# A change to a kernel

A Trainium2 kernel in raw Bass. Each change is traced through the code before it is run; then its result is given, and at the end why.

## The inputs

From the reference program:

~~~python
kernel_name = 'mk_xattn_ffn_d2_seqx_r2_418c9f'
~~~

The reference program's inputs, by name, type and shape:

~~~text
x: float32 [8, 100, 512]
ctx_1024: float32 [8, 722, 512]
L0_xattn_q_w: float32 [512, 512]
L0_xattn_q_b: float32 [512]
L0_xattn_k_w: float32 [512, 512]
L0_xattn_k_b: float32 [512]
L0_xattn_v_w: float32 [512, 512]
L0_xattn_v_b: float32 [512]
L0_xattn_o_w: float32 [512, 512]
L0_xattn_o_b: float32 [512]
L0_ffn_gamma: float32 [512]
L0_ffn_beta: float32 [512]
L0_ffn_Wg: float32 [8, 512]
L0_ffn_bg: float32 [8]
L0_ffn_W1: float32 [8, 2048, 512]
L0_ffn_b1: float32 [8, 2048]
L0_ffn_W2: float32 [8, 512, 2048]
L0_ffn_b2: float32 [8, 512]
L1_xattn_ln_g: float32 [512]
L1_xattn_ln_b: float32 [512]
L1_xattn_Wq: float32 [512, 1024]
L1_xattn_Wkv: float32 [512, 2048]
L1_xattn_Wm: float32 [512, 1024]
L1_xattn_Wo: float32 [1024, 512]
L1_xattn_bo: float32 [512]
L1_ffn_w_router: float32 [8, 512]
L1_ffn_w_gate: float32 [8, 1024, 512]
L1_ffn_w_up: float32 [8, 1024, 512]
L1_ffn_w_down: float32 [8, 512, 1024]
L1_ffn_ln_gamma: float32 [512]
L1_ffn_ln_beta: float32 [512]
~~~

## The kernel

This version passes the check below. Parts that the changes do not touch are left out, as marked.

~~~python
from contextlib import ExitStack
import numpy as np
import concourse.bass as bass
from concourse import mybir
F32 = mybir.dt.float32
F32R = mybir.dt.float32r
I32 = mybir.dt.int32
U32 = mybir.dt.uint32
ALU = mybir.AluOpType
ACT = mybir.ActivationFunctionType
AX = mybir.AxisListType.X
B, T, D, S = 8, 100, 512, 722
DC = D // 128
# ... lines 14 to 19 left out
INNER = H1 * HD1
IC = INNER // 128
# ... lines 22 to 26 left out
class Steps:
    def __init__(self, eng, sem, first=0):
        self.eng, self.sem, self.first, self.n = eng, sem, first, 0
# ... lines 30 to 32 left out
    def settle(self):
        self.eng.wait_ge(self.sem, self.first + self.n)
# ... lines 35 to 60 left out
def after(eng, sem, n):
    if type(n) is not int or n > 0:
        eng.wait_ge(sem, n)
# ... lines 64 to 79 left out
def attention_0(k):
    nc, a, ps = k.nc, k.a, k.ps
    with ExitStack() as c:
# ... lines 83 to 88 left out
        wv, wo = ([k.sb(c, f"a0_{n}_{part}", [128, DC, D], F32R) for part in ("hi", "lo")] for n in ("wv", "wo"))
# ... lines 90 to 117 left out
        names = "xn t xT q qs kk ks ch cl v vs s nm e p y yh ys o os".split()
# ... lines 119 to 126 left out
        def over_batches(loop, head, step, tail):
            head()
            with loop(0, B // 2 - 1) as i:
                step(2 * i + 1, 1, False)
                step(2 * i + 2, 0, False)
            step(B - 1, 1, True)
            tail(B - 1, 1)
        with nc.Block() as block:
            @block.sync
            def _(sp):
                for b in range(B):
                    sp.dma_start(k.x[:, b, :], a["x"][b]).then_inc(x_in[b >= FIRST], 16)
                def weights(n):
                    sp.dma_start(w[n][:], a[n + "_w"].rearrange("(c p) n -> p c n", p=128)).then_inc(w_in[n], 16)
                def load(b, u):
                    sp.wait_ge(m["v"], done_before(b))
                    src = a["ctxT"][bass.ds(b, 1)].rearrange("b (c p) s -> p (b c) s", p=128)
                    sp.dma_start(ctxT[u][:], src[:, :, 0:T]).then_inc(ctx_in[u], 16)
                sp.dma_start(qb[:], a["q_b"]).then_inc(b_in[0], 16)
                sp.dma_start(kb[:], a["k_b"]).then_inc(b_in[0], 16)
                weights("q")
                load(0, 0)
                weights("k")
                load(1, 1)
                weights("v")
                sp.dma_start(vb[:], a["v_b"].partition_broadcast(T)).then_inc(b_in[1], 16)
                weights("o")
                sp.dma_start(ob[:], a["o_b"].partition_broadcast(T)).then_inc(b_in[1], 16)
                with sp.Fori(1, B // 2) as i:
                    load(2 * i, 0)
                    load(2 * i + 1, 1)
            @block.gpsimd
            def _(pool):
                pool.memset(k.ident[:], 0.0).then_inc(made, 1)
                pool.memset(mask[:], 0.0).then_inc(made, 1)
                pool.memset(k.nhalf[:], -0.5).then_inc(made, 1)
                pool.wait_ge(made, 3)
                pool.affine_select(out=k.ident[:], in_=k.ident[:], compare_op=ALU.not_equal, fill=1.0,
                                   base=0, pattern=[[-1, 128]], channel_multiplier=1).then_inc(made, 1)
                pool.affine_select(out=mask[:], in_=mask[:], compare_op=ALU.is_ge, fill=NEG,
                                   base=0, pattern=[[-1, T]], channel_multiplier=1).then_inc(made, 1)
                root(k, pool, rs[:, 0:FIRST], va, ri, 1)
                root(k, pool, rs[:, FIRST:B], va, ri, 2)
                for u in range(2):
                    pool.memset(kD[u][:], 0.0).then_inc(kd_zero, 1)
                pool.memset(zero[:], 0.0).then_inc(zmade, 1)
                pool.wait_ge(zmade, 1)
                for t, n in ((k.rows, PASSES + 1), (k.outs, PASSES)):
                    for r in range(n):
                        pool.dma_start(t[CAP * r:CAP * (r + 1)].rearrange("(p s) d -> p (s d)", p=128),
                                       zero[:]).then_inc(zeroed, 16)
                pool.wait_ge(zeroed, 16 * (2 * PASSES + 1))
            @block.tensor
            def _(pe):
                for n in "t q kk v s y o".split():
# ... lines 182 to 197 left out
                def projections(b, u, first=False):
# ... lines 199 to 221 left out
                    pe.wait_ge(m["cl"], done(b))
# ... lines 223 to 270 left out
                def step(n, u, last):
                    projections(n, u)
                    turn_probabilities(n - 1, 1 - u, False)
                    scores(n, u, 0)
                    attended(n - 1, 1 - u, False)
                    scores(n, u, 1)
                    if not last:
                        turn(n + 1, 1 - u)
                    output(n - 1, 1 - u, False)
# ... lines 280 to 283 left out
                over_batches(pe.Fori, head, step, tail)
            @block.vector
            def _(dve):
                for n in "xn xT qs ks cl vs nm p ys os".split():
# ... lines 288 to 296 left out
                def normalise_rows(b, u):
                    dve.wait_ge(m["t"], done_before(b))
                    nc.vector.tensor_scalar(xn[u][:], at(k.x, b), at(mv, b)[:, 0:1], rs[:, bass.ds(b, 1)],
                                            ALU.subtract, ALU.mult).then_inc(m["xn"], 1)
# ... lines 301 to 319 left out
                def weights_low(n, part, name):
                    dve.wait_ge(wh_done, n)
                    nc.vector.tensor_tensor(part[1][:], w[name][:], part[0][:].bitcast(F32), ALU.subtract)\
                        .then_inc(wl_done, 1)
                def context_low(b, u):
                    dve.wait_ge(m["ch"], done(b))
                    nc.vector.tensor_tensor(ctxS[u][1][:], ctxT[u][:], ctxS[u][0][:].bitcast(F32), ALU.subtract)\
                        .then_inc(m["cl"], 1)
                def attended_low(b, u):
                    dve.wait_ge(m["yh"], done(b))
                    nc.vector.tensor_tensor(yT[u][1][:].rearrange("p c t -> p (c t)"), ps[:, 4, 0:DC * T],
                                            yT[u][0][:].rearrange("p c t -> p (c t)").bitcast(F32), ALU.subtract)\
# ... lines 332 to 375 left out
                def step(n, u, last):
                    own = Steps(dve, own_v, HEAD + STEP * (n - 1))
                    queries(n, u)
                    normalise(n - 1, 1 - u, own)
                    keys(n, u)
                    values(n, u)
                    if not last:
                        normalise_rows(n + 1, 1 - u)
                        context_low(n + 1, 1 - u)
                    attended_low(n - 1, 1 - u)
                    highest(n, u, own, last)
                    add_output(n - 1, own)
                    assert own.n == STEP
# ... lines 389 to 393 left out
                over_batches(dve.Fori, head, step, tail)
            @block.scalar
            def _(act):
                act.sem_inc(m["e"], AHEAD)
                act.sem_inc(m["yh"], AHEAD)
                act.sem_inc(m["ch"], AHEAD)
# ... lines 400 to 407 left out
                def copy_turned(b, u):
                    act.wait_ge(m["y"], done_before(b))
                    for g in range(4):
                        act.wait_ge(pt, 4 * b + g + 1)
                        nc.scalar.copy(PT[u][:, 4 * g:4 * g + 4, :].rearrange("p h t -> p (h t)"),
# ... lines 413 to 415 left out
                    nc.scalar.copy(yT[u][0][:].rearrange("p c t -> p (c t)"), ps[:, 4, 0:DC * T])\
                        .then_inc(m["yh"], 1)
                def context_high(b, u):
                    act.wait_ge(ctx_in[u], 8 * (b - u) + 16)
                    nc.scalar.copy(ctxS[u][0][:], ctxT[u][:]).then_inc(m["ch"], 1)
                def head():
                    context_high(0, 0)
                    context_high(1, 1)
                    for name, part in (("v", wv), ("o", wo)):
                        act.wait_ge(w_in[name], 16)
                        nc.scalar.copy(part[0][:], w[name][:]).then_inc(wh_done, 1)
                    exponents(0, 0)
                def step(n, u, last):
                    if not last:
                        context_high(n + 1, 1 - u)
                    copy_turned(n - 1, 1 - u)
                    exponents(n, u)
                over_batches(act.Fori, head, step, copy_turned)
def route(k, layer, rows):
    nc, a, ps = k.nc, k.a, k.ps
    L = f"r{layer}_"
    with ExitStack() as c:
# ... lines 438 to 453 left out
        before = k.sb(c, L + "before", [T, B + 1, E])
# ... lines 455 to 469 left out
        with nc.Block() as block:
            @block.sync
            def _(sp):
                sp.dma_start(wg[:], a[f"Wg{layer}"].rearrange("(c p) e -> p c e", p=128)).then_inc(w_in, 16)
                if layer == 0:
                    sp.dma_start(gam[:], a["gam0"]).then_inc(w_in, 16)
                    sp.dma_start(bet[:], a["bet0"]).then_inc(w_in, 16)
                    sp.dma_start(bg[:], a["bg0"].partition_broadcast(T)).then_inc(w_in, 16)
            @block.gpsimd
            def _(pool):
# ... lines 480 to 502 left out
            @block.tensor
            def _(pe):
                for b in range(B):
                    pe.wait_ge(norm, b + 1)
                    if b >= 4:
                        pe.wait_ge(x_done[b % 2], b // 2 - 1)
                    for cc in range(DC):
                        mm = nc.tensor.transpose(ps[:, b % 4, T * cc:T * cc + T],
                                                 rows[:, b, 128 * cc:128 * cc + 128], k.ident[0:T, 0:T])
                    mm.then_inc(t_done, 1)
                pe.wait_ge(w_in, 64 if layer == 0 else 16)
                for b in range(B):
                    pe.wait_ge(x_done[b % 2], b // 2 + 1)
                    for cc in range(DC):
                        mm = nc.tensor.matmul(ps[0:T, 4, E * b:E * b + E], xT[:, b, cc, :], wg[:, cc, :],
                                              start=cc == 0, stop=cc == DC - 1)
                mm.then_inc(lg, 1)
                pe.wait_ge(sel_r, 1)
                pe.wait_ge(made, 4)
                flat = sel[:].rearrange("p b e -> p (b e)")
                nc.tensor.matmul(ps[0:T, 5, 0:B * E], upper[:], flat, start=True, stop=True)
                nc.tensor.matmul(ps[0:T, 6, 0:B * E], ones[:], flat, start=True, stop=True).then_inc(cnt, 1)
            @block.vector
            def _(dve):
# ... lines 527 to 532 left out
                for b in range(B):
                    nc.vector.tensor_scalar(rows[:, b, :], k.x[:, b, :], mv[:, b, 0:1], scale[:, b:b + 1],
                                            ALU.subtract, ALU.mult).then_inc(norm, 1)
# ... lines 536 to 546 left out
                if layer == 0:
# ... lines 548 to 551 left out
                    for b in range(B):
                        own.note(nc.vector.tensor_scalar(k.x[:, b, :], k.x[:, b, :], rs[:, b:b + 1], mv[:, b, 0:1],
                                                         ALU.mult, ALU.subtract))
# ... lines 555 to 557 left out
                if layer == 0:
                    own.link(nc.vector.tensor_tensor(pr[:], logits, bg[:].unsqueeze(1).broadcast_to([T, B, E]), ALU.add))
                    own.link(nc.vector.tensor_reduce(sm[:], pr[:], AX, ALU.max))
                    nc.vector.tensor_tensor(pr[:], pr[:], bc(sm[:], E), ALU.subtract).then_inc(ex, 1)
# ... lines 562 to 584 left out
                else:
                    nc.vector.tensor_tensor(sm[:], m1[:, 1, :], m1[:, 0, :], ALU.subtract).then_inc(ex, 1)
# ... lines 587 to 613 left out
            @block.scalar
            def _(act):
                if layer == 0:
                    act.wait_ge(w_in, 64)
                for b in range(0, B, 2):
                    act.wait_ge(t_done, b + 1)
                    if layer == 0:
                        for cc in range(DC):
                            ins = nc.scalar.activation(xT[:, b, cc, :], ps[:, b % 4, T * cc:T * cc + T], ACT.Identity,
                                                       bias=bet[:, cc:cc + 1], scale=gam[:, cc:cc + 1])
                    else:
                        ins = nc.scalar.copy(xT[:, b].rearrange("p c t -> p (c t)"), ps[:, b % 4, 0:DC * T])
                    ins.then_inc(x_done[0], 1)
                act.wait_ge(ex, 1)
                if layer == 0:
                    nc.scalar.activation(pr[:], pr[:], ACT.Exp).then_inc(exd, 1)
                else:
                    nc.scalar.activation(sm[:], sm[:], ACT.Exp).then_inc(exd, 1)
def experts(k, layer, rows_in, s1=None):
    nc, a, ps = k.nc, k.a, k.ps
    L = f"e{layer}_"
# ... lines 635 to 644 left out
    with ExitStack() as c:
        raw = [k.sb(c, f"{L}raw{q}", [128, 4, 512]) for q in range(RAW)]
        hi = [[k.sb(c, f"{L}hi{u}_{n}", [128, 4, 512], F32R) for n in range(CH)] for u in range(2)]
        lo = [[k.sb(c, f"{L}lo{u}_{n}", [128, 4, 512], F32R) for n in range(CH)] for u in range(2)]
# ... lines 649 to 677 left out
        with nc.Block() as block:
            @block.sync
            def _(sp):
# ... lines 681 to 702 left out
                with sp.Fori(0, n) as j:
# ... lines 704 to 707 left out
                if s1 is not None:
# ... lines 709 to 713 left out
            @block.gpsimd
            def _(pool):
                for b in range(B):
                    for j in range(2):
                        pool.indirect_dma_start(out=k.rows[:, :],
                                                out_offset=bass.IndirectOffsetOnAxis(ap=k.slot[:, j, b:b + 1], axis=0),
                                                in_=rows_in[:, b, :], in_offset=None).then_inc(scattered, 16)
                n = pool.value_load(last, min_val=LEAST, max_val=PASSES)
                pool.sem_inc(y_free, 1)
                with pool.Fori(0, n) as j:
                    pool.wait_ge(y_v, j + 2)
                    pool.wait_ge(y_a, j + 2)
                    pool.dma_start(k.outs[bass.ds(j * CAP, CAP), :].rearrange("(s p) d -> p s d", p=128), y[:])\
                        .then_inc(y_out, 16)
                    pool.wait_ge(y_out, j * 16 + 16)
                    pool.sem_inc(y_free, 1)
            @block.tensor
            def _(pe):
# ... lines 732 to 745 left out
                with pe.Fori(0, n) as j:
# ... lines 747 to 780 left out
            @block.vector
            def _(dve):
# ... lines 783 to 792 left out
                def low(j, g, i):
                    q = g * CH + i
                    dve.wait_ge(hi_done, Q * j + q + 1)
                    nc.vector.tensor_tensor(lo[g % 2][i][:], raw[q % RAW][:], hi[g % 2][i][:].bitcast(F32), ALU.subtract)\
# ... lines 797 to 807 left out
                def rows_low(j):
                    dve.wait_ge(xh_done, j + 1)
                    nc.vector.tensor_tensor(xl[:], xf[:], xh[:].bitcast(F32), ALU.subtract).then_inc(xl_done, 1)
# ... lines 811 to 816 left out
                with dve.Fori(0, n) as j:
                    for kb in range(NB):
# ... lines 819 to 826 left out
                        nc.vector.tensor_tensor(hl[kb % 4][:], hf[kb % 4][:], hh[kb % 4][:].bitcast(F32),
                                                ALU.subtract).then_inc(h_done, 1)
# ... lines 829 to 838 left out
            @block.scalar
            def _(act):
# ... lines 841 to 848 left out
                def high(j, g, i):
# ... lines 850 to 852 left out
                    nc.scalar.copy(hi[g % 2][i][:], raw[q % RAW][:]).then_inc(hi_done, 1)
                def rows(j):
                    act.wait_ge(t_done, j + 2)
                    act.wait_ge(xl_done, j + 1)
                    if gated:
                        ins = nc.scalar.copy(xf[:, :, 128:256], ps[:, 7, :].rearrange("p (c t) -> p c t", c=DC))
# ... lines 859 to 863 left out
                def rows_high(j):
# ... lines 865 to 867 left out
                    nc.scalar.copy(xh[:], xf[:]).then_inc(xh_done, 1)
# ... lines 869 to 874 left out
                with act.Fori(0, n) as j:
# ... lines 876 to 894 left out
                    nc.scalar.copy(y[:, 1, :], ps[:, 5, :]).then_inc(y_a, 1)
def combine(k, layer):
    nc, a, ps = k.nc, k.a, k.ps
    L = f"c{layer}_"
    EARLY = B - 2
    with ExitStack() as c:
# ... lines 901 to 916 left out
        with nc.Block() as block:
            @block.sync
            def _(sp):
                if layer == 0:
                    sp.dma_start(y[T:T + E, 1], a["b2"].unsqueeze(1).broadcast_to([E, B, D])).then_inc(c_in, 16)
                else:
                    sp.dma_start(lg[:], a["gam1"].partition_broadcast(T)).then_inc(c_in, 16)
                    sp.dma_start(lb[:], a["bet1"].partition_broadcast(T)).then_inc(c_in, 16)
                    for b in range(B):
                        sp.wait_ge(fin, b + 1)
                        sp.dma_start(a["out"][b], k.x[:, b, :]).then_inc(stored, 16)
                    sp.wait_ge(stored, 16 * B)
            @block.gpsimd
            def _(pool):
                for b in range(B):
                    for j in range(2):
                        pool.indirect_dma_start(out=y[0:T, j, b, :], out_offset=None, in_=k.outs[:, :],
                                                in_offset=bass.IndirectOffsetOnAxis(ap=k.slot[:, j, b:b + 1], axis=0))\
                            .then_inc(y_in[b], 16)
                if layer == 1:
                    root(k, pool, rs[:, 0:EARLY], va, ri, 1)
                    root(k, pool, rs[:, EARLY:B], va, ri, 2)
            @block.tensor
            def _(pe):
                if layer == 0:
                    for b in range(B):
                        pe.wait_ge(dr, b + 1)
                        mm = nc.tensor.transpose(ps[0:T + E, b // 4, T * (b % 4):T * (b % 4) + T], dg[:, 1, b, :],
                                                 k.ident[0:T, 0:T])
                    mm.then_inc(wt, 1)
                    pe.wait_ge(wc, 1)
                    pe.wait_ge(c_in, 16)
                for b in range(B):
                    pe.wait_ge(dr, b + 1)
                    pe.wait_ge(y_in[b], 32)
                    nc.tensor.matmul(ps[0:T, b, :], dg[:, 0, b, 0:T], y[0:T, 0, b, :], start=True, stop=False)
                    second = (dT[:, b, :], y[:, 1, b, :]) if layer == 0 else (dg[:, 1, b, 0:T], y[0:T, 1, b, :])
                    nc.tensor.matmul(ps[0:T, b, :], *second, start=False, stop=True).then_inc(added, 1)
            @block.vector
            def _(dve):
# ... lines 957 to 978 left out
                else:
# ... lines 980 to 982 left out
                    for part in (slice(0, EARLY), slice(EARLY, B)):
                        for b in range(B)[part]:
# ... lines 985 to 987 left out
                            own.note(nc.vector.scalar_tensor_tensor(out=z[:, b, :], in0=ps[0:T, b, :],
                                                                    scalar=mv[:, b, 0:1], in1=lg[:],
                                                                    op0=ALU.subtract, op1=ALU.mult))
# ... lines 991 to 996 left out
class Attention1:
    AHEAD = 2
    def __init__(self, k, ctx):
        nc = k.nc
        self.q = nc.dram_tensor("own_q", (B, 128, IC, T), F32, kind="Internal").ap()
        self.kk = nc.dram_tensor("own_k", (B, 128, IC, T), F32, kind="Internal").ap()
        self.v = nc.dram_tensor("own_v", (B, T, INNER), F32, kind="Internal").ap()
        self.wo = k.sb(ctx, "a1_wo", [128, IC, D])
        self.gam = k.sb(ctx, "a1_gam", [128, DC])
        self.bet = k.sb(ctx, "a1_bet", [128, DC])
    def context_weights(self, k, ctx):
        self.wm = [k.sb(ctx, f"a1_wm{n}", [128, DC, INNER], F32R) for n in range(2)]
        self.craw = [k.sb(ctx, f"a1_craw{u}", [128, S]) for u in range(2)]
# ... lines 1010 to 1016 left out
def project(k, s1):
    nc, a, ps = k.nc, k.a, k.ps
    N = 4 * T
    with ExitStack() as c:
        CHUNKS = 8
        later = [k.sb(c, f"p_raw{n}", [128, DC, 512]) for n in range(4)]
        raw = [s1.ahead(n) if n < s1.AHEAD else later[n % 4][:] for n in range(CHUNKS)]
# ... lines 1024 to 1040 left out
        pj, st_a, st_v = k.sem("p_projected"), k.sem("p_staged_act"), k.sem("p_staged_dve")
# ... lines 1042 to 1047 left out
        with nc.Block() as block:
            @block.sync
            def _(sp):
                sp.sem_inc(st_free, 2)
                for n in range(s1.AHEAD, CHUNKS):
                    if n >= s1.AHEAD + 4:
                        sp.wait_ge(lo_done, n - 3)
                    sp.dma_start(raw[n], s1.chunk(a, n)).then_inc(w_in[n], 16)
                for cc in range(2):
                    sp.dma_start(s1.craw[cc][:], a["ctxT"][0, 128 * cc:128 * cc + 128, :]).then_inc(ctx_in, 16)
                sp.wait_ge(ctx_in, 32)
            @block.gpsimd
            def _(pool):
                root(k, pool, rs[:], va, ri, 1)
                for t, n in ((s1.q, 0), (s1.kk, 1)):
                    for i in range(2):
                        for half in range(2):
                            g = 4 * n + 2 * i + half
                            pool.wait_ge(st_a, 2 * g + 2 + 2)
                            pool.wait_ge(st_v, 2 * g + 2 + 2)
                            pool.dma_start(out_of(t, i, half), stage[half][:].rearrange("p b m t -> p b (m t)"))\
                                .then_inc(st_out, 16)
                            pool.wait_ge(st_out, 16 * (g + 1))
                            pool.sem_inc(st_free, 1)
                for n in range(2):
                    for b in range(B):
                        u = b % 2
                        pool.wait_ge(v_st[u], 4 * n + b // 2 + 1)
                        pool.dma_start(s1.v[b][:, 512 * n:512 * n + 512], vst[u][:]).then_inc(v_out[u], 16)
                for u in range(2):
                    pool.wait_ge(v_out[u], 16 * B)
            @block.tensor
            def _(pe):
                pe.sem_inc(pj, 8)
# ... lines 1082 to 1092 left out
                for t in range(2):
                    for i in range(2):
                        pe.wait_ge(lo_done, 2 * t + i + 1)
                        for half in range(2):
                            if t == 0 and i == 0:
                                pe.wait_ge(xl_r, 4 * half + 4)
                            for m in range(4):
# ... lines 1100 to 1107 left out
                                mm.then_inc(pj, 1)
                                if t == 0 and job < 3:
                                    turn(5 + job)
                for n in range(2):
                    pe.wait_ge(lo_done, 4 + n + 1)
                    for b in range(B):
# ... lines 1114 to 1122 left out
                        mm.then_inc(pj, 1)
            def staged_v(eng, copy, u):
                def run(n):
                    for b in range(u, B, 2):
                        eng.wait_ge(pj, 8 + 32 + 8 * n + b + 1)
                        if 4 * n + b // 2 >= 1:
                            eng.wait_ge(v_out[u], 16 * (4 * n + b // 2))
                        copy(vst[u][:], ps[0:T, b % 4, :]).then_inc(v_st[u], 1)
                return run
            @block.vector
            def _(dve):
# ... lines 1134 to 1136 left out
                def low_of(n, dst, top):
                    dve.wait_ge(hi_done, n + 1)
                    nc.vector.tensor_tensor(dst, raw[n],
                                            top.bitcast(F32), ALU.subtract).then_inc(lo_done, 1)
# ... lines 1141 to 1146 left out
                def rows_low(b):
                    dve.wait_ge(xh_r, b + 1)
                    nc.vector.tensor_tensor(xl[:, :, T * b:T * b + T], xf[:, :, T * b:T * b + T],
                                            xh[:, :, T * b:T * b + T].bitcast(F32), ALU.subtract).then_inc(xl_r, 1)
# ... lines 1151 to 1156 left out
                for b in range(B):
                    if b >= 2:
                        dve.wait_ge(t_done, b - 1)
                    nc.vector.tensor_scalar(xn[b % 2][:], k.x[:, b, :], mv[:, b, 0:1], rs[:, b:b + 1],
                                            ALU.subtract, ALU.mult).then_inc(xn_r, 1)
# ... lines 1162 to 1168 left out
                for t in range(2):
                    for i in range(2):
                        for half in range(2):
                            dve.wait_ge(st_free, 4 * t + 2 * i + half + 1)
                            for m in (1, 3):
                                job = 8 * i + 4 * half + m
                                dve.wait_ge(pj, 16 * t + job + 8 + 1)
# ... lines 1176 to 1189 left out
            @block.scalar
            def _(act):
                act.sem_inc(st_a, 2)
                nc.scalar.copy(hi[0][:], raw[0]).then_inc(hi_done, 1)
                for b in range(B):
# ... lines 1195 to 1201 left out
                    nc.scalar.copy(xh[:, :, T * b:T * b + T], xf[:, :, T * b:T * b + T]).then_inc(xh_r, 1)
                def high(n, dst):
                    if n >= s1.AHEAD:
                        act.wait_ge(w_in[n], 16)
                    nc.scalar.copy(dst, raw[n]).then_inc(hi_done, 1)
                for t in range(2):
                    for i in range(2):
                        for half in range(2):
                            act.wait_ge(st_free, 4 * t + 2 * i + half + 1)
                            for m in (0, 2):
                                job = 8 * i + 4 * half + m
                                act.wait_ge(pj, 16 * t + job + 8 + 1)
                                nc.scalar.activation(stage[half][:, :, m, :], ps[:, m, 0:N].rearrange("p (b t) -> p b t", t=T),
                                                     ACT.Identity, scale=scale[t]).then_inc(st_a, 1)
                            if half == 0:
                                if i == 0:
                                    act.wait_ge(pj, 16 * t + 8)
                                    high(2 * t + 1, hi[1][:])
                                else:
                                    act.wait_ge(pj, 16 * t + 16)
                                    high(2 * t + 2, hi[0][:])
                run = staged_v(act, nc.scalar.copy, 0)
                act.wait_ge(pj, 8 + 32)
                high(5, hi[1][:])
                high(6, s1.wm[0][:, :, 0:512])
                run(0)
                high(7, s1.wm[0][:, :, 512:1024])
                run(1)
def attend(k, s1):
    nc, a, ps = k.nc, k.a, k.ps
    HALF = [(0, 362), (362, S - 362)]
    WIDE = [(0, 512), (512, KEYS - 512)]
    SLOTS = 4
    PAIRS = B * IC
    OUTPUT_AT = 1
    SPLIT_AT = {2 + cc: cc for cc in range(DC)}
    LOAD_AT = {0: (0, 1), 1: (2,), 2: (3,)}
    with ExitStack() as c:
        craw = s1.craw + [k.sb(c, f"a1_craw{u}", [128, S]) for u in range(2, DC)]
        ch = [k.sb(c, f"a1_ch{u}", [128, DC, S], F32R) for u in range(2)]
        cl = [k.sb(c, f"a1_cl{u}", [128, DC, S], F32R) for u in range(2)]
        q = [k.sb(c, f"a1_q{u}", [128, T]) for u in range(SLOTS)]
        kT = [k.sb(c, f"a1_kT{u}", [128, KEYS]) for u in range(SLOTS)]
        v = [k.sb(c, f"a1_v{u}", [128, len(KB1), 128]) for u in range(SLOTS)]
        P = [k.sb(c, f"a1_P{u}", [T, KEYS]) for u in range(4)]
        PT = [k.sb(c, f"a1_PT{u}", [128, len(KB1), T]) for u in range(4)]
        yT = [k.sb(c, f"a1_yT{u}", [128, IC, T]) for u in range(2)]
        bo = k.sb(c, "a1_bo", [T, D])
        nmax = k.sb(c, "a1_nmax", [T, H1])
        sums = k.sb(c, "a1_sums", [T, H1])
        rinv = k.sb(c, "a1_rinv", [T, H1])
        craw_in = [k.sem(f"a1_craw_in{cc}") for cc in range(DC)]
        ch_done, cl_done = k.sem("a1_ch_done"), k.sem("a1_cl_done")
        qk_in = [k.sem(f"a1_qk_in{s}") for s in range(SLOTS)]
        v_in = [k.sem(f"a1_v_in{s}") for s in range(SLOTS)]
        pj, k_a, k_v = k.sem("a1_projected"), k.sem("a1_keys_act"), k.sem("a1_keys_dve")
        vt, v_done = k.sem("a1_values_turned"), k.sem("a1_values_copied")
        sc, nm, ex = k.sem("a1_scores"), k.sem("a1_max"), k.sem("a1_exp")
        ri, pn, pt = k.sem("a1_rinv"), k.sem("a1_prob"), k.sem("a1_prob_turned")
        pt_a, pt_v = k.sem("a1_probT0_act"), k.sem("a1_probT1_dve")
        yd, ys = k.sem("a1_y"), k.sem("a1_yT_ready")
        o_in = k.sem("a1_o_in")
        od, os_, own_v = k.sem("a1_o"), k.sem("a1_added"), k.sem("a1_dve_own")
        def two_banks(n):
            return ps[:, n:n + 2, :].rearrange("p a n -> p (a n)")
        def over_steps(eng, step):
            def batch(b, u):
                for m in range(IC):
                    step(b, u, m)
            batch(0, 0)
            with eng.Fori(0, (B - 2) // 2) as i:
                batch(2 * i + 1, 1)
                batch(2 * i + 2, 0)
            batch(B - 1, 1)
        def exists(p):
            return type(p) is not int or 0 <= p < PAIRS
        def later(b):
            return type(b) is not int or b < B - 1
        with nc.Block() as block:
            @block.sync
            def _(sp):
                def context(b, cc):
                    after(sp, cl_done, DC * (b - 1) + cc + 1)
                    sp.dma_start(craw[cc][:], a["ctxT"][bass.ds(b, 1), 128 * cc:128 * cc + 128, :]
                                 .rearrange("b p s -> p (b s)")).then_inc(craw_in[cc], 16)
                def own(b, m):
                    b, m = b + m // IC, m % IC
                    p, s = IC * b + m, m % SLOTS
                    if not exists(p):
                        return
                    after(sp, sc, p - SLOTS + 1)
                    sp.dma_start(q[s][:], s1.q[bass.ds(b, 1), :, m, :].rearrange("b p t -> p (b t)"))\
                        .then_inc(qk_in[s], 16)
                    sp.dma_start(kT[s][:, 0:T], s1.kk[bass.ds(b, 1), :, m, :].rearrange("b p t -> p (b t)"))\
                        .then_inc(qk_in[s], 16)
                    after(sp, yd, p - SLOTS + 1)
                    sp.dma_start(v[s][0:T, 0, :], s1.v[bass.ds(b, 1), :, 128 * m:128 * m + 128]
                                 .rearrange("b t n -> t (b n)")).then_inc(v_in[s], 16)
                for cc in range(2):
                    sp.sem_inc(craw_in[cc], 16)
                for cc in range(2, DC):
                    context(0, cc)
                for m in range(SLOTS - 1):
                    own(0, m)
                sp.dma_start(s1.wo[:], a["Wo"].rearrange("(c p) n -> p c n", p=128)).then_inc(o_in, 16)
                sp.dma_start(bo[:], a["bo"].partition_broadcast(T)).then_inc(o_in, 16)
                def step(b, u, m):
                    if m in LOAD_AT and later(b):
                        for cc in LOAD_AT[m]:
                            context(b + 1, cc)
                    own(b, m + SLOTS - 1)
                over_steps(sp, step)
            @block.tensor
            def _(pe):
                def memory(p, b, u, m, half, first=False):
                    if half == 0:
                        after(pe, k_a, p)
                        after(pe, ys, p - 3)
                    else:
                        after(pe, k_v, p)
                    start, wide = HALF[half]
                    for cc in range(DC):
                        if m == 0 and half == 0:
                            pe.wait_ge(cl_done, DC * b + cc + 1)
                        cut = slice(128 * m, 128 * m + 128)
                        for t, (w, x) in enumerate(((s1.wm[0], ch[u]), (s1.wm[0], cl[u]), (s1.wm[1], ch[u]))):
                            mm = nc.tensor.matmul(ps[:, 6 + half, 0:wide], w[:, cc, cut], x[:, cc, start:start + wide],
                                                  start=cc == 0 and t == 0, stop=cc == DC - 1 and t == 2)
                    mm.then_inc(pj, 1)
                def memory_ahead(b, u, m, half):
                    if exists(IC * b + m + 2):
                        if m + 2 < IC:
                            memory(IC * b + m + 2, b, u, m + 2, half)
                        else:
                            memory(IC * b + m + 2, b + 1, 1 - u, m + 2 - IC, half)
                def turn_values(p, m):
                    pe.wait_ge(k_a, p + 1)
                    pe.wait_ge(k_v, p + 1)
                    if exists(p - 2):
                        pe.wait_ge(pt_v, p - 1)
                    else:
                        after(pe, v_done, p)
                    for nb, (first, size) in enumerate(MB):
                        mm = nc.tensor.transpose(ps[0:size, 4 + nb // 4, 128 * (nb % 4):128 * (nb % 4) + 128],
                                                 kT[m % SLOTS][:, first:first + size], k.ident[:])
                    mm.then_inc(vt, 1)
                def scores(p, b, m):
                    s = m % SLOTS
                    pe.wait_ge(qk_in[s], 32 * (2 * b + m // SLOTS + 1))
                    pe.wait_ge(k_a, p + 1)
                    pe.wait_ge(k_v, p + 1)
                    after(pe, ex, 2 * p)
                    for f, (first, wide) in enumerate(WIDE):
                        for two in range(2):
                            r = slice(HD1 * two, HD1 * two + HD1)
                            mm = nc.tensor.matmul(ps[0:T, 2 * two + f, 0:wide], q[s][r, :],
                                                  kT[s][r, first:first + wide], start=True, stop=True)
                    mm.then_inc(sc, 1)
                def turn(p, m, two):
                    pe.wait_ge(pn, 2 * p + two + 1)
                    if two == 0:
                        after(pe, v_done, p + 2 if exists(p + 1) else p + 1)
# ... lines 1364 to 1379 left out
                    for n, (first, size) in enumerate(KB1):
                        for two in range(2):
                            mm = nc.tensor.matmul(ps[HD1 * two:HD1 * two + HD1, 6, 384:384 + T],
                                                  v[s][0:size, n, HD1 * two:HD1 * two + HD1],
                                                  PT[(2 * m + two) % 4][0:size, n, :],
                                                  start=n == 0, stop=n == len(KB1) - 1)
                    mm.then_inc(yd, 1)
                def output(b, u):
                    pe.wait_ge(ys, IC * (b + 1))
                    if later(b):
                        pe.wait_ge(k_v, IC * (b + 1) + OUTPUT_AT + 3)
                    for j in range(IC):
                        mm = nc.tensor.matmul(ps[0:T, 7, :], yT[u][:, j, :], s1.wo[:, j, :],
                                              start=j == 0, stop=j == IC - 1)
                    mm.then_inc(od, 1)
                def back(b, m):
                    return (b, m - 1) if m >= 1 else (b - 1, IC - 1)
                def step(b, u, m):
                    p = IC * b + m
                    scores(p, b, m)
                    prev = exists(p - 1)
                    if prev:
                        turn(p - 1, back(b, m)[1], 0)
                    memory_ahead(b, u, m, 0)
                    if prev:
                        turn(p - 1, back(b, m)[1], 1)
                    if m == OUTPUT_AT + 1:
                        after(pe, os_, b)
                    memory_ahead(b, u, m, 1)
                    if exists(p + 1):
                        turn_values(p + 1, (m + 1) % IC)
                    if prev:
                        attended(p - 1, *back(b, m))
                    if m == OUTPUT_AT and exists(p - IC):
                        output(b - 1, 1 - u)
                for half in range(2):
                    memory(0, 0, 0, 0, half)
                for half in range(2):
                    memory(1, 0, 0, 1, half)
                turn_values(0, 0)
                pe.wait_ge(o_in, 32)
                over_steps(pe, step)
                for two in range(2):
                    turn(PAIRS - 1, IC - 1, two)
                attended(PAIRS - 1, B - 1, IC - 1)
                output(B - 1, 1)
            @block.vector
            def _(dve):
                def split(b, u, cc):
                    dve.wait_ge(ch_done, DC * b + cc + 1)
                    nc.vector.tensor_tensor(cl[u][:, cc, :], craw[cc][:], ch[u][:, cc, :].bitcast(F32), ALU.subtract)\
                        .then_inc(cl_done, 1)
                def keys(p, m):
                    dve.wait_ge(pj, 2 * p + 2)
                    start, wide = HALF[1]
                    nc.vector.tensor_copy(kT[m % SLOTS][:, T + start:T + start + wide], ps[:, 7, 0:wide])\
                        .then_inc(k_v, 1)
                def highest(p, m, two):
                    h = 2 * m + two
                    dve.wait_ge(sc, p + 1)
                    nc.vector.tensor_reduce(nmax[:, h:h + 1], two_banks(2 * two)[0:T, 0:KEYS], AX, ALU.max, negate=True)\
                        .then_inc(nm, 1)
                def normalise(p, m, two):
                    h = 2 * m + two
                    dve.wait_ge(ex, 2 * p + two + 1)
                    nc.vector.reciprocal(rinv[:, h:h + 1], sums[:, h:h + 1]).then_inc(ri, 1)
                    dve.wait_ge(ri, 2 * p + two + 1)
                    nc.vector.tensor_scalar(P[h % 4][:], P[h % 4][:], rinv[:, h:h + 1], None, ALU.mult)\
                        .then_inc(pn, 1)
                def turned(p, m):
                    dve.wait_ge(pt, 2 * p + 2)
                    to = PT[(2 * m + 1) % 4]
                    nc.vector.tensor_copy(to[:, 0:5, :].rearrange("p n t -> p (n t)"), ps[:, 4, 0:5 * T])
                    nc.vector.tensor_copy(to[:, 5:7, :].rearrange("p n t -> p (n t)"), ps[:, 5, 0:2 * T])\
                        .then_inc(pt_v, 1)
                def add_output(b):
                    xb = at(k.x, b)
                    dve.wait_ge(od, b + 1)
                    nc.vector.tensor_tensor(xb, xb, ps[0:T, 7, :], ALU.add).then_inc(os_, 1)
                    dve.wait_ge(os_, b + 1)
                    nc.vector.tensor_tensor(xb, xb, bo[:], ALU.add).then_inc(own_v, 1)
                    dve.wait_ge(own_v, b + 1)
                    nc.vector.bn_stats(at(k.st, b), xb)
                def step(b, u, m):
                    p = IC * b + m
                    highest(p, m, 0)
                    highest(p, m, 1)
                    normalise(p, m, 0)
                    if exists(p - 1):
                        turned(p - 1, (m - 1) % IC)
                    normalise(p, m, 1)
                    if exists(p + 2):
                        keys(p + 2, (m + 2) % IC)
                    if m in SPLIT_AT and later(b):
                        split(b + 1, 1 - u, SPLIT_AT[m])
                    if m == OUTPUT_AT and exists(p - IC):
                        add_output(b - 1)
                for cc in range(DC):
                    split(0, 0, cc)
                for m in range(2):
                    keys(m, m)
                over_steps(dve, step)
                turned(PAIRS - 1, IC - 1)
                add_output(B - 1)
            @block.scalar
            def _(act):
                def split(b, u, cc):
                    act.wait_ge(craw_in[cc], 16 * b + 16)
                    nc.scalar.copy(ch[u][:, cc, :], craw[cc][:]).then_inc(ch_done, 1)
                def keys(p, m):
                    act.wait_ge(pj, 2 * p + 1)
                    start, wide = HALF[0]
                    nc.scalar.copy(kT[m % SLOTS][:, T + start:T + start + wide], ps[:, 6, 0:wide]).then_inc(k_a, 1)
                def exponent(p, m, two):
                    h = 2 * m + two
                    act.wait_ge(nm, 2 * p + two + 1)
                    nc.scalar.activation(P[h % 4][:], two_banks(2 * two)[0:T, 0:KEYS], ACT.Exp, bias=nmax[:, h:h + 1],
                                         accum_out=sums[:, h:h + 1]).then_inc(ex, 1)
                def turned(p, m):
                    act.wait_ge(pt, 2 * p + 1)
                    to = PT[2 * m % 4]
                    nc.scalar.copy(to[:, 0:5, :].rearrange("p n t -> p (n t)"), ps[:, 4, 0:5 * T])
                    nc.scalar.copy(to[:, 5:7, :].rearrange("p n t -> p (n t)"), ps[:, 5, 0:2 * T]).then_inc(pt_a, 1)
                def values(p, m):
                    act.wait_ge(vt, p + 1)
                    to = v[m % SLOTS]
                    nc.scalar.copy(to[:, 1:5, :].rearrange("p n d -> p (n d)"), ps[:, 4, :])
                    nc.scalar.copy(to[:, 5:7, :].rearrange("p n d -> p (n d)"), ps[:, 5, 0:256]).then_inc(v_done, 1)
                def attended(p, u, m):
                    act.wait_ge(yd, p + 1)
                    nc.scalar.copy(yT[u][:, m, :], ps[:, 6, 384:384 + T]).then_inc(ys, 1)
                def step(b, u, m):
                    p = IC * b + m
                    if exists(p - 1):
                        turned(p - 1, (m - 1) % IC)
                    exponent(p, m, 0)
                    exponent(p, m, 1)
                    if exists(p + 2):
                        keys(p + 2, (m + 2) % IC)
                    if exists(p + 1):
                        values(p + 1, (m + 1) % IC)
                    if exists(p - 1):
                        attended(p - 1, u if m >= 1 else 1 - u, (m - 1) % IC)
                    if m in SPLIT_AT and later(b):
                        split(b + 1, 1 - u, SPLIT_AT[m])
                for cc in range(DC):
                    split(0, 0, cc)
                for m in range(2):
                    keys(m, m)
                values(0, 0)
                over_steps(act, step)
                turned(PAIRS - 1, IC - 1)
                attended(PAIRS - 1, 1, IC - 1)
def build(nc, a):
    with ExitStack() as ctx:
        k = Core(nc, ctx, a)
        def routed(layer, s1=None):
            with ExitStack() as c:
                rows = k.sb(c, f"rows{layer}", [T, B, D])
                route(k, layer, rows)
                k.end_stage()
                experts(k, layer, rows, s1)
                k.end_stage()
        attention_0(k)
        k.end_stage()
        with ExitStack() as shared:
            s1 = Attention1(k, shared)
            routed(0, s1)
            combine(k, 0)
            k.end_stage()
            s1.context_weights(k, shared)
            for stage in (project, attend):
                stage(k, s1)
                k.end_stage()
        routed(1)
        combine(k, 1)
        k.end_stage()
def lay_out(i):
    g = {n: np.asarray(v) for n, v in i.items()}
    def chunks_in(w, fg):
        return w.reshape(E, fg, 512, DC, 128).transpose(0, 1, 4, 3, 2).reshape(E * fg, 128, DC, 512)
    def chunks_out(w, fg):
        return w.reshape(E, D, fg, 4, 128).transpose(0, 2, 4, 3, 1).reshape(E * fg, 128, 4, D)
    def column(b):
        return b.reshape(-1, 128).T
    p0, p1, q0, q1 = "L0_xattn_", "L1_xattn_", "L0_ffn_", "L1_ffn_"
    return {k_: np.ascontiguousarray(v) for k_, v in {
        "x": g["x"], "ctxT": g["ctx_1024"].transpose(0, 2, 1),
        "q_w": g[p0 + "q_w"], "k_w": g[p0 + "k_w"], "v_w": g[p0 + "v_w"], "o_w": g[p0 + "o_w"],
        "q_b": column(g[p0 + "q_b"]), "k_b": column(g[p0 + "k_b"]), "v_b": g[p0 + "v_b"], "o_b": g[p0 + "o_b"],
        "gam0": column(g[q0 + "gamma"]), "bet0": column(g[q0 + "beta"]),
        "Wg0": g[q0 + "Wg"].T, "bg0": g[q0 + "bg"],
        "w1": chunks_in(g[q0 + "W1"], 4), "b1": g[q0 + "b1"].reshape(E * 16, 128).T,
        "wout0": chunks_out(g[q0 + "W2"], 4), "b2": g[q0 + "b2"],
        "ln_g": column(g[p1 + "ln_g"]), "ln_b": column(g[p1 + "ln_b"]),
# ... lines 1575 to 1588 left out
~~~

## The check

Each version is built for the chip and then run in the instruction-level simulator with its race detector on. The run must end, and the outputs must be finite and agree with the reference within bounds. A version can fail by a data race, a semaphore race, a deadlock, NaN or inf, wrong values, a read of memory that it has not written, or a refusal by the build. The simulator fills memory that was never written with NaN and refuses most reads of bytes that still belong to an earlier tile. The race detector takes semaphore waits and drains, with what follows from them, as order. Queue order serves between TensorE's matmuls and transposes, except in the row-tile case below; on another engine it does not order a compute instruction's write after an earlier compute instruction's read, whatever the distance. It also counts as data races, when nothing orders them, two engines on one PSUM bank and 32-partition quadrant, reads included; two matmuls from different row tiles of one tiling mode into one bank and quadrant; and two Pool instructions in which different Q7 cores both read or both write the same 16 partitions, the cores being counted from each operand's start partition. A wait on an engine's compute instruction covers its earlier compute instructions. Most reads of SBUF or PSUM bytes last written under another tensor's name are refused, padding included.

## Change 1, to the kernel above

~~~diff
--- before.py
+++ after.py
@@ -1311,6 +1311,21 @@
                             context(b + 1, cc)
                     own(b, m + SLOTS - 1)
                 over_steps(sp, step)
+            @block.gpsimd
+            def _(pool):
+                def split(b, u, cc):
+                    pool.wait_ge(craw_in[cc], 16 * b + 16)
+                    after(pool, pj, 2 * IC * (b - 1))
+                    if type(b) is int and b == 1:
+                        pool.wait_ge(ch_done, DC)
+                    pool.tensor_copy(ch[u][:, cc, :], craw[cc][:]).then_inc(ch_done, 1)
+                    pool.wait_ge(ch_done, DC * b + cc + 1)
+                    pool.tensor_tensor(cl[u][:, cc, :], craw[cc][:], ch[u][:, cc, :].bitcast(F32), ALU.subtract)\
+                        .then_inc(cl_done, 1)
+                def step(b, u, m):
+                    if m in SPLIT_AT and later(b):
+                        split(b + 1, 1 - u, SPLIT_AT[m])
+                over_steps(pool, step)
             @block.tensor
             def _(pe):
                 def memory(p, b, u, m, half, first=False):
@@ -1425,9 +1440,9 @@
                 output(B - 1, 1)
             @block.vector
             def _(dve):
-                def split(b, u, cc):
-                    dve.wait_ge(ch_done, DC * b + cc + 1)
-                    nc.vector.tensor_tensor(cl[u][:, cc, :], craw[cc][:], ch[u][:, cc, :].bitcast(F32), ALU.subtract)\
+                def split(cc):
+                    dve.wait_ge(ch_done, cc + 1)
+                    nc.vector.tensor_tensor(cl[0][:, cc, :], craw[cc][:], ch[0][:, cc, :].bitcast(F32), ALU.subtract)\
                         .then_inc(cl_done, 1)
                 def keys(p, m):
                     dve.wait_ge(pj, 2 * p + 2)
@@ -1470,12 +1485,10 @@
                     normalise(p, m, 1)
                     if exists(p + 2):
                         keys(p + 2, (m + 2) % IC)
-                    if m in SPLIT_AT and later(b):
-                        split(b + 1, 1 - u, SPLIT_AT[m])
                     if m == OUTPUT_AT and exists(p - IC):
                         add_output(b - 1)
                 for cc in range(DC):
-                    split(0, 0, cc)
+                    split(cc)
                 for m in range(2):
                     keys(m, m)
                 over_steps(dve, step)
@@ -1483,9 +1496,9 @@
                 add_output(B - 1)
             @block.scalar
             def _(act):
-                def split(b, u, cc):
-                    act.wait_ge(craw_in[cc], 16 * b + 16)
-                    nc.scalar.copy(ch[u][:, cc, :], craw[cc][:]).then_inc(ch_done, 1)
+                def split(cc):
+                    act.wait_ge(craw_in[cc], 16)
+                    nc.scalar.copy(ch[0][:, cc, :], craw[cc][:]).then_inc(ch_done, 1)
                 def keys(p, m):
                     act.wait_ge(pj, 2 * p + 1)
                     start, wide = HALF[0]
@@ -1520,10 +1533,8 @@
                         values(p + 1, (m + 1) % IC)
                     if exists(p - 1):
                         attended(p - 1, u if m >= 1 else 1 - u, (m - 1) % IC)
-                    if m in SPLIT_AT and later(b):
-                        split(b + 1, 1 - u, SPLIT_AT[m])
                 for cc in range(DC):
-                    split(0, 0, cc)
+                    split(cc)
                 for m in range(2):
                     keys(m, m)
                 values(0, 0)
~~~

### Trace

**1. Hunks, in order.**
- Hunk 1 adds a `gpsimd` program to `attend`. Its `split` waits on `craw_in[cc]`, `pj` and `ch_done`, copies `craw[cc]` to `ch[u][:, cc, :]`, and subtracts into `cl[u][:, cc, :]`. It increments `ch_done` and `cl_done`, for batches 1 to 7.
- Hunk 2 narrows the DVE `split` to batch 0: it reads `craw[cc]` and `ch[0]`, writes `cl[0]`, increments `cl_done`.
- Hunk 3 removes the DVE in-loop split; the prologue call becomes `split(cc)`.
- Hunk 4 narrows the ACT `split` to batch 0: it writes `ch[0]` and increments `ch_done`.
- Hunk 5 removes the ACT in-loop split and changes its prologue call.

`ch_done` and `cl_done` now each have two incrementing engines. No buffer is added.

**2. Operand legality on Pool.** `pool.tensor_copy(ch[u][:, cc, :], craw[cc][:])` and the `tensor_tensor` use SBUF tensors only, `[128, 722]`, four bytes per element. GpSimd lacks PSUM access, and no PSUM operand appears. The copy's output is F32R, the same dtype the ACT copy wrote. The Trainium skill does not say how Pool rounds F32R, so a small doubt stays there.

**3. Pool copy followed by subtract.** The subtract reads `ch` from the instruction just before. Between them stands `pool.wait_ge(ch_done, DC * b + cc + 1)`. For b=1, cc=0 this is 5: ACT's four plus Pool's one. Both instructions start at partition 0, so each core also keeps its own 16 partitions. The read is ordered, provided ACT's four are already counted, which the next step tests.

**4. `ch_done` with two incrementers.** ACT gives counts 1 to 4; DVE waits for `cc + 1`, at most 4. Could a Pool increment stand in for an ACT one? For b=1 the number is a plain int in the first batch (`batch(0, 0)` calls `split(1, 1, cc)`), so `pool.wait_ge(ch_done, DC)` is emitted before the first Pool copy. All four ACT increments precede Pool's first. Later batches come from Pool alone and follow in its program. That hand-over is closed by the DC wait.

**5. `ch` and `cl` reuse.** For b=2, `ch[0]` was read by the batch-0 matmuls. `after(pool, pj, 2 * IC * (b - 1))` gives 2·8·1 = 16, which is both halves of pairs 0 to 7 (the DVE's `sums` layout and `PAIRS = B * IC` fit IC = 8). For b=7 it gives 96, pairs 0 to 47, so batch 5 is done. For b=1 the value is 0 and `after` emits nothing; `ch[1]` and `cl[1]` have no earlier reader in this stage. The write-after-read side of PE is covered.

**6. Could the new program deadlock?** At b=0, m=2, Pool needs `craw_in[0] >= 32`. SP loads `context(1, 0)` at m=0 after `cl_done >= 1`, from the DVE prologue. PE first needs `cl_done >= 5` for pair 8, reached by `memory_ahead` at m=6; Pool splits at m=2 to 5 depend on SP, ACT and, from b=2, on `pj` of an earlier batch. At b=1, Pool needs `pj >= 16`; pair 7 is projected in step p=5. No cycle. The last split is from batch 6 into 7; `later(7)` is false. The loop shape matches the others.

**7. `craw` reuse.** `context(b, cc)` waits `cl_done >= DC * (b - 1) + cc + 1`. For b=2, cc=0 that is 5, Pool's first subtract, and a wait on it covers Pool's earlier copy too. For b=1, cc=1 it is 2, meant to be DVE's second subtract, which reads `craw[1]`. Whether count 2 must be DVE's is the next question.

**8. `cl_done` with two incrementers.** DVE supplies counts 1 to 4 from its prologue, one per `split(cc)`. Pool's first increment is for b=1, cc=0, meant to be count 5. What orders it after DVE's fourth?
- `pool.wait_ge(craw_in[0], 32)`: the second 16 comes from `context(1, 0)`, issued by SP after `after(sp, cl_done, 1)`. This orders Pool after DVE's first subtract only. SP's waits for `context(1, 1)` to `context(1, 3)` come later in its queue than that DMA, and Pool's first split waits on none of them.
- `after(pool, pj, 0)`: nothing emitted.
- `pool.wait_ge(ch_done, DC)`: ACT's four copies are complete, which enables DVE's subtracts but does not wait for any of them. ACT waits on nothing from DVE before these copies.
- `pool.wait_ge(ch_done, 5)`: Pool's own increment.

The order chain therefore holds DVE's subtract 0 before Pool's first `cl_done` increment, and leaves DVE's subtracts 1 to 3 unordered with it.

**9. Waits exposed to it.** Take a schedule with DVE delayed after its first subtract: `cl_done` = 1. SP loads `craw[0]` for batch 1, ACT finishes `ch_done` = 4, Pool copies and subtracts, and `cl_done` = 2. Now:
- PE's `pe.wait_ge(cl_done, DC * b + cc + 1)` with b=0, cc=1 passes at 2, and the matmul reads `cl[0][:, 1, :]` which DVE has not written.
- SP's wait of 2 for `context(1, 1)` passes, and the DMA overwrites `craw[1]` while DVE's second subtract still needs it.

The same holds for counts 3 and 4. In the passing code DVE alone incremented `cl_done`, so count 2 always meant its second subtract. Here a wait can be met by different increments.

**10. Would real timing hide it?** Pool's first cl_done increment follows a DMA with about 2 µs of fixed cost and two Pool passes of 722 elements, so in the simulated run DVE likely finishes its four first and values would be right. Between engines the detector accepts only waits and drains, with what follows from them, as order, and none links DVE's subtracts 1 to 3 to Pool's increment. The data hazards of step 9 rest on the same gap, but in the likely timing the wait is met by DVE's increments; the ambiguous count is what is reported.

**11. Remaining places.** The removed DVE and ACT in-loop splits take with them their waits on `ch_done` and `craw_in`. In the old ACT split, no printed wait on `pj` stood inside it; ACT's `keys` waits supplied the order, and Pool's explicit `pj` wait replaces that. Other ACT and DVE work, `keys`, `values` and `turned`, waits on its own semaphores. DVE's `keys(p, m)` waits `pj` and does not use the removed ones.

**12. Weighing.** The `ch_done` hand-over is guarded by the DC wait, but `cl_done` has no counterpart: Pool's increment is unordered with three DVE increments that PE and SP count on. The forecast is a semaphore race on `cl_done`, ahead of the data race that would follow from it on `cl[0]` or `craw[1]`. A Pool dtype refusal is a lesser doubt.

Verdict before the run: it fails with a semaphore race (chance of passing: 13 in 100).

### Result

The version failed with a semaphore race.

~~~text
SemaphoreRace: Pool (I-4450) increments semaphore 105:a1_cl_done from 4 to 5 and is not ordered after PE (I-4558)'s wait for it >= 2, which can be met by DVE (I-7418) (incremented it to 2) and also by this update: on hardware the wait may pass after either.
~~~

## Trying a fix

Step 8 names this fault: Pool (I-4450) moves a1_cl_done from 4 to 5 on Pool's first subtract, PE (I-4558) waits for 2, and DVE (I-7418) is the second prologue subtract. Pool must wait for all DC DVE subtracts first, beside its ch_done hand-over.

~~~diff
--- before.py
+++ after.py
@@ -1319,4 +1319,5 @@
                     if type(b) is int and b == 1:
                         pool.wait_ge(ch_done, DC)
+                        pool.wait_ge(cl_done, DC)
                     pool.tensor_copy(ch[u][:, cc, :], craw[cc][:]).then_inc(ch_done, 1)
                     pool.wait_ge(ch_done, DC * b + cc + 1)
~~~

Before Pool's first increment, only DVE can bring cl_done to 4, so Pool's increments follow every one counted by the waits of PE and SP for 1 to 4. The DVE prologue needs only the first context loads and ACT's copies, so no cycle arises. Buffer reuse stays covered by pj and cl_done. The remaining risks are a fault hidden until now and Pool's F32R rounding. Chance of passing: 88 in 100.

The patched version passed the check.

The pass confirms that the hand-over on `cl_done` was the whole reported fault, and that the Pool split runs under the check (simulator only, not run on a chip). The patch cures the fault and keeps the change. It gives up the overlap of Pool's first copy with DVE's prologue subtracts; by the same rule the wait could stand just before Pool's subtract instead (not run), since only that increments `cl_done`.

## Why change 1 failed

The deciding rule is that of a wait for at least a count: an increment it did not count, if large enough to stand in for one that it counted, is safe only when ordered after the wait, or after the increments that it counted. Before the change DVE alone incremented `cl_done`, in the order of its own program, which met the rule. After it, Pool's first increment was ordered neither after the waits of PE and SP for 2 to 4 nor after all the DVE increments that they count.

The fault could show on a chip (not run): the Trainium skill's architecture overview says engines synchronize only through semaphores, so PE could read `cl[0][:, 1, :]` before DVE wrote it.

The trace in hindsight. The forecast was right; steps 8 and 9 decided it and hold, and step 9 named the very wait that the message reports. Step 10's guess that DVE would finish first is borne out by "from 4 to 5". Step 5's eight pairs rest on left-out `H1` and `HD1`. The `sums` layout and `PAIRS = B * IC`, which step 5 cites, do not give the number, but the printed slice `512:1024` of `wm` agrees with it.

The patched version keeps the Pool program and passes, so steps 5 and 6 on buffer reuse and deadlock held under the check, and the F32R doubt of step 2 did not show there. Step 4's `ch_done` hand-over drew no report in either run. The patched version does not test that wait alone: DVE's four subtracts each wait for ACT's copy, so the new wait for four on `cl_done` implies it. The hazards of step 9 on `cl[0]` and `craw[1]` are closed by the same new wait.

To carry over. When part of a producer's work moves to another engine but keeps its counting semaphore, check that each increment of the new engine is ordered, by any chain of waits, after every wait that must not count it or after the increments which that wait counts. A wait for the old engine's last count on that semaphore is one way; a wait on another semaphore serves only if it implies this order, which the one on `ch_done` did not.
